# Start-up order of the first projection group: weight split, modulation rows, and the waits that release ScalarE and GpSimd

A Trainium2 kernel in raw Bass, reviewed for correctness before it was run.

## The reference

~~~python
import numpy as np
import jax
import jax.numpy as jnp
def _softmax(x, axis=-1):
    return jax.nn.softmax(x, axis=axis)
def _gelu(x):
    return jax.nn.gelu(x, approximate=True)
def _silu(x):
    return jax.nn.silu(x)
def _sigmoid(x):
    return jax.nn.sigmoid(x)
def _layernorm(x, axis=-1, eps=1e-05):
    m = jnp.mean(x, axis=axis, keepdims=True)
    v = jnp.var(x, axis=axis, keepdims=True)
    return (x - m) / jnp.sqrt(v + eps)
def _scatter_add(tgt, idx, src, axis=0):
    return tgt.at[idx].add(src)
def _segment_sum(src, seg, n):
    return jax.ops.segment_sum(src, seg, n)
kernel_name = 'mk_adaln_d1_jaxref_r4_289a54'
def setup_inputs(seed: int=0):
    np.random.seed(seed)
    _w = jnp.asarray
    def _L0_attn_setup():
        import jax, jax.numpy as jnp
        import numpy as np
        HID = 512
        HEADS = 16
        HD = HID // HEADS
        EPS = 1e-06
        def _heads(x, b, s):
            return x.reshape(b, s, HEADS, HD).transpose(0, 2, 1, 3)
        key = jax.random.key(seed)
        ks = jax.random.split(key, 9)
        s = 1.0 / np.sqrt(HID)
        return {'hidden_states': jax.random.normal(ks[0], (4, 1024, HID), jnp.float32), 'q_w': jax.random.normal(ks[1], (HID, HID), jnp.float32) * s, 'q_b': jnp.zeros((HID,), jnp.float32), 'k_w': jax.random.normal(ks[2], (HID, HID), jnp.float32) * s, 'k_b': jnp.zeros((HID,), jnp.float32), 'v_w': jax.random.normal(ks[3], (HID, HID), jnp.float32) * s, 'v_b': jnp.zeros((HID,), jnp.float32), 'o_w': jax.random.normal(ks[4], (HID, HID), jnp.float32) * s, 'o_b': jnp.zeros((HID,), jnp.float32)}
    _L0_attn_in = _L0_attn_setup()
    def _L0_ffn_setup():
        import jax, jax.numpy as jnp
        import numpy as np
        HIDDEN = 512
        INTER = 1376
        LUT_SIZE = 16
        def _ghost_linear(x, idx, lut):
            w = lut[idx]
            return jnp.einsum('bsh,oh->bso', x, w)
        key = jax.random.key(seed)
        k_x, k_lut, k_g, k_u, k_d = jax.random.split(key, 5)
        x = jax.random.normal(k_x, (2, 1024, HIDDEN), dtype=jnp.float32)
        lut = jax.random.normal(k_lut, (LUT_SIZE,), dtype=jnp.float32) * 0.02
        gate_idx = jax.random.randint(k_g, (INTER, HIDDEN), 0, LUT_SIZE, dtype=jnp.int32)
        up_idx = jax.random.randint(k_u, (INTER, HIDDEN), 0, LUT_SIZE, dtype=jnp.int32)
        down_idx = jax.random.randint(k_d, (HIDDEN, INTER), 0, LUT_SIZE, dtype=jnp.int32)
        return {'x': x, 'lut': lut, 'gate_idx': gate_idx, 'up_idx': up_idx, 'down_idx': down_idx}
    _L0_ffn_in = _L0_ffn_setup()
    _L0_c = _w((lambda *s: np.random.randn(*s).astype(np.float32) * 0.05)(2, 512))
    _L0_wmod = _w((lambda *s: np.random.randn(*s).astype(np.float32) * 0.05)(512, 6 * 512) * 512 ** (-0.5))
    _d = {'L0_attn_hidden_states': _L0_attn_in['hidden_states'], 'L0_attn_q_w': _L0_attn_in['q_w'], 'L0_attn_q_b': _L0_attn_in['q_b'], 'L0_attn_k_w': _L0_attn_in['k_w'], 'L0_attn_k_b': _L0_attn_in['k_b'], 'L0_attn_v_w': _L0_attn_in['v_w'], 'L0_attn_v_b': _L0_attn_in['v_b'], 'L0_attn_o_w': _L0_attn_in['o_w'], 'L0_attn_o_b': _L0_attn_in['o_b'], 'L0_ffn_lut': _L0_ffn_in['lut'], 'L0_ffn_gate_idx': _L0_ffn_in['gate_idx'], 'L0_ffn_up_idx': _L0_ffn_in['up_idx'], 'L0_ffn_down_idx': _L0_ffn_in['down_idx'], 'L0_c': _L0_c, 'L0_wmod': _L0_wmod}
    _x0 = _d['L0_attn_hidden_states']
    _d['L0_attn_hidden_states'] = jax.random.normal(jax.random.fold_in(jax.random.key(seed), 1), (2, 2048, 512), dtype=_x0.dtype)
    del _x0
    return _d
def reference(L0_attn_hidden_states, L0_attn_q_w, L0_attn_q_b, L0_attn_k_w, L0_attn_k_b, L0_attn_v_w, L0_attn_v_b, L0_attn_o_w, L0_attn_o_b, L0_ffn_lut, L0_ffn_gate_idx, L0_ffn_up_idx, L0_ffn_down_idx, L0_c, L0_wmod):
    def _L0_attn_ref(hidden_states, q_w, q_b, k_w, k_b, v_w, v_b, o_w, o_b):
        import jax, jax.numpy as jnp
        import numpy as np
        HID = 512
        HEADS = 16
        HD = HID // HEADS
        EPS = 1e-06
        def _heads(x, b, s):
            return x.reshape(b, s, HEADS, HD).transpose(0, 2, 1, 3)
        b, s, _ = hidden_states.shape
        q = _heads(hidden_states @ q_w.T + q_b, b, s)
        k = _heads(hidden_states @ k_w.T + k_b, b, s)
        v = _heads(hidden_states @ v_w.T + v_b, b, s)
        qp = jax.nn.elu(q) + 1.0
        kp = jax.nn.elu(k) + 1.0
        kv = jnp.einsum('bhsd,bhse->bhde', kp, v)
        z = jnp.einsum('bhsd,bhd->bhs', qp, kp.sum(axis=2))[..., None]
        attn = jnp.einsum('bhsd,bhde->bhse', qp, kv) / (z + EPS)
        out = attn.transpose(0, 2, 1, 3).reshape(b, s, HID)
        return out @ o_w.T + o_b
    def _L0_ffn_ref(x, lut, gate_idx, up_idx, down_idx):
        import jax, jax.numpy as jnp
        import numpy as np
        HIDDEN = 512
        INTER = 1376
        LUT_SIZE = 16
        def _ghost_linear(x, idx, lut):
            w = lut[idx]
            return jnp.einsum('bsh,oh->bso', x, w)
        gate = _ghost_linear(x, gate_idx, lut)
        up = _ghost_linear(x, up_idx, lut)
        h = jax.nn.silu(gate) * up
        return _ghost_linear(h, down_idx, lut)
    x = L0_attn_hidden_states
    mod = (_silu(L0_c) @ L0_wmod).reshape(L0_c.shape[0], 6, 1, -1)
    sa, ca, ga, sb, cb, gb = (mod[:, 0], mod[:, 1], mod[:, 2], mod[:, 3], mod[:, 4], mod[:, 5])
    ga = (2 * (ga >= 0) - 1) * jnp.maximum(jnp.abs(ga), 0.25)
    gb = (2 * (gb >= 0) - 1) * jnp.maximum(jnp.abs(gb), 0.25)
    h = _layernorm(x, axis=-1) * (1 + ca) + sa
    x = x + ga * _L0_attn_ref(h, L0_attn_q_w, L0_attn_q_b, L0_attn_k_w, L0_attn_k_b, L0_attn_v_w, L0_attn_v_b, L0_attn_o_w, L0_attn_o_b)
    h = _layernorm(x, axis=-1) * (1 + cb) + sb
    x = x + gb * _L0_ffn_ref(h, L0_ffn_lut, L0_ffn_gate_idx, L0_ffn_up_idx, L0_ffn_down_idx)
    return x
_drawn_inputs = setup_inputs
def setup_inputs(seed=0):
    import zlib
    import numpy as np
    out = dict(_drawn_inputs(seed))
    spreads = {'L0_attn_q_b': (0.0, 0.8),
     'L0_attn_k_b': (0.0, 0.8),
     'L0_attn_v_b': (0.0, 0.329),
     'L0_attn_o_b': (0.0, 0.312)}
    factors = {'L0_attn_q_w': 8.0, 'L0_attn_k_w': 8.0, 'L0_attn_v_w': 8.0}
    for name, (base, spread) in spreads.items():
        noise = np.random.default_rng([zlib.crc32(name.encode()), seed]).standard_normal(out[name].shape)
        drawn = base * np.exp(spread * noise) if base else spread * noise
        out[name] = jnp.asarray(drawn.astype(out[name].dtype))
    for name, factor in factors.items():
        out[name] = (out[name] * factor).astype(out[name].dtype)
    return out
~~~

## The kernel before

This version passed the check below.

Parts that the change does not touch are left out, as marked.

~~~python
from contextlib import ExitStack
import concourse.bass as bass
from concourse import mybir
ALU = mybir.AluOpType
ACT = mybir.ActivationFunctionType
AX = mybir.AxisListType
F32 = mybir.dt.float32
F16 = mybir.dt.float16
U32 = mybir.dt.uint32
I32 = mybir.dt.int32
RMAX = bass.bass_isa.ReduceOp.max
P = 128
BATCHES, SEQ, HID = 2, 2048, 512
HEADS = 16
HEAD = HID // HEADS
INTER = 1376
TABLE = 16
KC = HID // P
GROUP = 512
TILES = GROUP // P
GROUPS = BATCHES * SEQ // GROUP
PER_BATCH = SEQ // GROUP
FC = -(-INTER // P)
TAIL = INTER - (FC - 1) * P
OUTS = 2 * TILES + KC
LN_EPS = 1e-5
ATTN_EPS = 1e-6
EXPONENT, MAGNITUDE = 0x7F800000, 0x7FFFFFFF
PARTS = 3
PIECES = FC * PARTS
LOOK_0, LOOK_PAIR, LOOK_5, LOOK_6, LOOK_7 = 5, 7, 4, 2, 3
LOOK_A = LOOK_0 + 2 * LOOK_PAIR + LOOK_5 + LOOK_6 + LOOK_7
LOOK_B0 = PIECES - LOOK_A
LOOK_STEPS = [
# ... lines 35 to 41 left out
LOOK_BUFS = ("r", "b", "c", "d", "m0", "m1", "m2")
STEPS = len(LOOK_STEPS)
C_MAX, C_AMAX, C_POW, C_INV = 0, 8, 16, 24
S_K, S_V, S_Q, S_H1, S_H2, S_LUT, S_M0, S_M1 = range(8)
C_SPLIT, C_INV_K, C_INV_V, C_INV_Q, C_NEG_Q, C_INV_G, C_HID, C_INV_D, C_INV_O, C_TMP = 32, 33, 34, 35, 36, 37, 38, 39, 40, 42
def adaln_kernel(nc, x, qwT, qb, kwT, kb, vwT, vb, owT, ob, lut, gateT, upT, downT, cT, wmod, out):
    with ExitStack() as ctx:
        def sb(name, shape, dt):
            return ctx.enter_context(nc.sbuf_tensor(name, shape, dt))
        def sem(name):
            return ctx.enter_context(nc.semaphore(name))
# ... lines 53 to 113 left out
        ga_row = sb("ga_row", [P, BATCHES, HID], F32)
        gb_row = sb("gb_row", [P, BATCHES, HID], F32)
        qb_col = sb("qb_col", [P, KC], F32)
        qb_neg = sb("qb_neg", [P, KC], F32)
        at = 3 * 2 * GROUP
        ct = part(look_flat, at, F32, KC, BATCHES)
        silu_c = part(look_flat, at + 8, F32, KC, BATCHES)
        mods = part(look_flat, at + 16, F32, 4, KC, BATCHES)
        lut_f = part(look_flat, at + 48, F32, 1, TABLE)[:, 0]
        lut_s = part(look_flat, at + 64, F32, 1, TABLE)[:, 0]
        modm = sb("modm", [P, 4, KC, BATCHES], F32)
        ksq = sb("ksq", [P, BATCHES, KC], F32)
        krec = sb("krec", [P, KC], F32)
        tab = sb("tab", [P, TABLE], U32)
        tab_x = sb("tab_x", [P, TABLE // 2], U32)
        tab_h = tab[:, :].bitcast(F16).rearrange("p (k h) -> p k h", h=2)
        sc = sb("sc", [P, 44], F32)
        stats = sb("stats", [P, TILES, 6], F32)
        mv = sb("mv", [P, TILES, 2], F32)
        ve = sb("ve", [P, TILES], F32)
        rstd = sb("rstd", [P, TILES], F32)
        nmr = sb("nmr", [P, TILES], F32)
        half = sb("half", [P, TILES], F32)
        bank = [ctx.enter_context(nc.psum_tensor(f"bank{i}", [P, HID], F32)) for i in range(8)]
        kv_bank = [bank[6 + i][:, 0:2 * (P + 1)].rearrange("p (k n) -> p k n", k=2) for i in range(2)]
        qp_dram = nc.dram_tensor("qp_dram", (GROUPS, P, KC * GROUP), F32, kind="Internal").ap()
        def sems(names):
            return (sem(n) for n in names.split())
        c_in, lut_in, rows_in, idx_first, idx_rest = sems("c_in lut_in rows_in idx_first idx_rest")
        raw_in = [sem(f"raw{n}_in") for n in "kvq"]
        mod_in = [sem(f"mod{m}_in") for m in range(6)]
        ow_in = [sem("ow0_in"), sem("ow1_in")]
        consts, silu_done, rep_done, cols_done, rows_done, rows_read = sems(
            "consts silu_done rep_done cols_done rows_done rows_read")
        maxed, reduced, dve_step, pool_step, h1_ready, q_ready, obga_ready, w_split = sems(
            "maxed reduced dve_step pool_step h1_ready q_ready obga_ready w_split")
        att_done, attT_done, attT_read, m_done, m_read, m_ready = sems(
            "att_done attT_done attT_read m_done m_read m_ready")
        x_in = [sem("x_in0"), sem("x_in1")]
        stats_raw, stats_done, ve_done, rstd_done, nmr_done, xn_done = sems(
            "stats_raw stats_done ve_done rstd_done nmr_done xn_done")
        xT_done, h_f_done, h_done, proj_done = sems("xT_done h_f_done h_done proj_done")
        k_read, k_biased, k_neg, k_pos, k_act, kp_done, v_read = sems(
            "k_read k_biased k_neg k_pos k_act kp_done v_read")
        q_neg, q_read, q_act, qp_done, qp_out = sems("q_neg q_read q_act qp_done qp_out")
        kv_done, kv_read = sems("kv_done kv_read")
        look, looked = sems("look looked")
        waited = sem("waited")
        q0_in, q_in, qs_done, z_done, z_read, rec_done, qn_f_done, qn_hi_done, qn_done = sems(
            "q0_in q_in qs_done z_done z_read rec_done qn_f_done qn_hi_done qn_done")
        o_done, xob_done, x1_done, stats2_raw, stats2_done, ve2_done, rstd2_done, nmr2_done, xn2_done = sems(
            "o_done xob_done x1_done stats2_raw stats2_done ve2_done rstd2_done nmr2_done xn2_done")
        x2T_done, h2_f_done, h2_done = sems("x2T_done h2_f_done h2_done")
        gate_done, up_done, silu_g_done, hid_f_done, hid_hi_done, hid_done, down_done = sems(
            "gate_done up_done silu_g_done hid_f_done hid_hi_done hid_done down_done")
        y_read, y_done = sems("y_read y_done")
        stored = [sem("stored0"), sem("stored1")]
        last_sum, last_stored = sems("last_sum last_stored")
        block = ctx.enter_context(nc.Block())
        xv = x.rearrange("b (g t p) d -> (b g) p t d", t=TILES, p=P)
        ov = out.rearrange("b (g t p) d -> (b g) p t d", t=TILES, p=P)
        def chunked(w, k=KC):
            return w.rearrange("(k p) n -> p k n", k=k)
        def flat(v):
            return v.rearrange("p k n -> p (k n)")
        def c1(i):
            return sc[:, bass.ds(i, 1)]
        def rows_of(j):
            return P if j < FC - 1 else TAIL
        def last_use(j):
            return j - 1 if j >= 2 else -j
        def wait_apart(eng, s, n):
            eng.wait_ge(s, n)
            eng.sem_inc(waited, 1)
        def run(extra, at):
            for piece in extra.get(at, ()):
                piece()
        XN_SLOT, XT_SLOT, M_LATE = 3, 5, 1
        ROW_BANK, COL_BANK = (4, 5, 0, 1), (7, 0)
        def primed(eng, pairs):
            for s, n in pairs:
                eng.sem_inc(s, n)
        @block.sync
        def _(sp):
# ... lines 198 to 207 left out
            sp.dma_start(raw[1], chunked(vwT)).then_inc(raw_in[1], 16)
            for row, src in ((kb_row[:], kb), (vb_row[:], vb), (obga[:, 0], ob), (obga[:, 1], ob)):
                sp.dma_start(row, src.partition_broadcast(P)).then_inc(rows_in, 16)
            sp.dma_start(qb_col[:], qb).then_inc(rows_in, 16)
            sp.dma_start(raw[2], chunked(qwT)).then_inc(raw_in[2], 16)
            load_mod(5)
# ... lines 214 to 216 left out
            def load_indices(j, s):
# ... lines 218 to 220 left out
                sp.dma_start(ffn_idx[0:m, j, 2].rearrange("p k n -> p (k n)"), downT[j * P:j * P + m, :]).then_inc(s, 16)
            sp.wait_ge(w_split, 2)
            load_indices(0, idx_first)
            load_indices(1, idx_first)
            sp.wait_ge(w_split, 3)
            for j in (2, 3):
                load_indices(j, idx_rest)
            sp.wait_ge(rows_done, 4)
            sp.wait_ge(cols_done, 2)
            for j in range(4, FC):
                if j == FC - 1:
                    sp.wait_ge(consts, 2)
                load_indices(j, idx_rest)
            def stage_a(g, par, load):
                if load:
                    sp.wait_ge(xT_done, 4 * g + 4)
                    sp.dma_start(xg[:, par], xv[g + 2]).then_inc(x_in[par], 16)
                sp.wait_ge(qp_done, 4 * g + 8)
                sp.dma_start(qp_dram[g], flat(qp[:])).then_inc(qp_out, 16)
            stage_a(0, 0, True)
            with sp.Fori(0, 2) as pair:
                for par in (1, 0):
                    stage_a(2 * pair + (2 - par), par, True)
            stage_a(5, 1, True)
            sp.wait_ge(looked, 1)
            sp.dma_start(owt[0], chunked(owT)).then_inc(ow_in[0], 16)
            sp.wait_ge(xT_done, 4 * 6 + 4)
            sp.dma_start(xg[:, 0], xv[0]).then_inc(x_in[0], 16)
            stage_a(6, 0, False)
            sp.wait_ge(proj_done, OUTS * 7 + 2 * OUTS)
            sp.wait_ge(qp_out, 16 + 16)
            sp.dma_start(flat(q0), qp_dram[0]).then_inc(q0_in, 16)
            stage_a(7, 1, False)
            sp.wait_ge(qp_out, 16 * 8 + 16)
            sp.dma_start(flat(qp[:]), qp_dram[1]).then_inc(q_in, 16)
# ... lines 256 to 284 left out
        def _(pool):
# ... lines 286 to 288 left out
            def link(ins):
                step[0] += 1
                ins.then_inc(pool_step, 1)
                pool.wait_ge(pool_step, step[0])
            link(pool.memset(ident[:], 0.0))
            link(pool.affine_select(out=ident[:], in_=ident[:], compare_op=ALU.not_equal, fill=1.0, base=0,
# ... lines 295 to 301 left out
            def all_max(n, count):
                pool.wait_ge(maxed, count)
                pool.partition_all_reduce(c1(C_AMAX + n), c1(C_MAX + n), P, RMAX).then_inc(reduced, 1)
                pool.wait_ge(reduced, count)
            def norm(n, ready, s_ve, s_rstd, s_nmr):
                wait_apart(pool, ready, 4 * n + 4)
# ... lines 308 to 329 left out
            def qp_sum(g, c):
                pool.wait_ge(q_act, 4 * g + c + 1)
                pool.tensor_tensor(qp[:, c], q_e, qp[:, c], ALU.add).then_inc(qp_done, 1)
            def stage_a(g, par, more, extra={}, late=0):
                for o in range(OUTS):
                    if o < 2 * TILES and o % 2 == 0:
# ... lines 336 to 344 left out
                    run(extra, o)
            def qn_lo(n, c):
                k = 4 * n + c + 1
                pool.wait_ge(qn_hi_done, k)
                pool.tensor_tensor(qn[:, 1, c], qn_f[:, c % 2], qn[:, 0, c], ALU.subtract).then_inc(qn_done, 1)
            def xob(n, par):
                wait_apart(pool, x_in[par], 64 + 16 * (n // 2 + 1))
                wait_apart(pool, obga_ready, n // PER_BATCH + 1)
                for t in range(TILES):
                    pool.tensor_tensor(xg[:, par, t], xg[:, par, t], obga[:, n // PER_BATCH], ALU.add).then_inc(xob_done, 1)
            def xn_b(n, par, rows):
                norm(n, stats2_done, ve2_done, rstd2_done, nmr2_done)
                wait_apart(pool, x2T_done, 4 * n + 4)
                for t in range(TILES):
                    pool.tensor_scalar(rows[:, t], xg[:, par, t], rstd[:, t:t + 1], nmr[:, t:t + 1],
                                       ALU.mult, ALU.add).then_inc(xn2_done, 1)
            def h_lo_b(n, par, c):
                pool.wait_ge(h2_f_done, 4 * n + c + 5)
                pool.tensor_tensor(h[:, par, 1, c], h_f[:, c % 2], h[:, par, 0, c], ALU.subtract).then_inc(h2_done, 1)
            all_max(S_LUT, 1)
            norm(0, stats_done, ve_done, rstd_done, nmr_done)
            all_max(S_K, 2)
            all_max(S_H1, 3)
            all_max(S_V, 4)
            for c in range(KC):
                h_lo_a(0, 0, c)
            pool.wait_ge(h_done, 8)
            all_max(S_Q, 5)
            def h2_max():
                pool.wait_ge(xn_done, 4 * 1 + 4)
                all_max(S_H2, 6)
            def clear_tail():
                pool.wait_ge(cols_done, 2)
                pool.memset(w_ffn[:, (FC - 1) * PARTS * GROUP:PIECES * GROUP], 0).then_inc(consts, 1)
            stage_a(0, 0, True, {4: [h2_max, clear_tail]})
            with pool.Fori(0, 2) as pair:
                for par in (1, 0):
                    stage_a(2 * pair + (2 - par), par, True)
            stage_a(5, 1, True)
            def m0_max():
                pool.wait_ge(xn_done, 4 * 7 + 4)
                pool.wait_ge(kp_done, 4 * 6 + 3 + 4)
                pool.wait_ge(k_biased, 4 * 6 + 4)
                all_max(S_M0, 7)
            stage_a(6, 0, True, {6: [m0_max]}, M_LATE)
            stage_a(7, 1, False, {2: [lambda: xob(0, 0)], 5: [lambda: qn_lo(0, 0)], 6: [lambda: qn_lo(0, 1)],
                                  8: [lambda: qn_lo(0, 2)], 9: [lambda: qn_lo(0, 3)]})
            xn_b(0, 0, xg[:, 1])
            for c in range(KC):
                h_lo_b(0, 0, c)
            def hid_lo(g, j):
                m, i = rows_of(j), j % 2
                pool.wait_ge(hid_hi_done, FC * g + j + 1)
                pool.tensor_tensor(hid[0:m, i, 1], hid_f[0:m, i], hid[0:m, i, 0], ALU.subtract).then_inc(hid_done, 1)
            def stage_b(g, par, more, load, extra={}):
                n, np = g + 1, 1 - par
                before = {1: [lambda: qn_lo(n, 0)], 2: [lambda: qn_lo(n, 1)], 3: [lambda: qn_lo(n, 2), lambda: xob(n, np)],
                          4: [lambda: qn_lo(n, 3)], 9: [lambda: h_lo_b(n, np, 1)], 10: [lambda: h_lo_b(n, np, 3)]}
                after = {6: [lambda: xn_b(n, np, xn2)], 8: [lambda: h_lo_b(n, np, 0)], 9: [lambda: h_lo_b(n, np, 2)]}
                for j in range(FC):
                    if more:
                        run(before, j)
                    hid_lo(g, j)
                    if more:
                        run(after, j)
                    run(extra, j)
                for t in range(TILES):
                    pool.wait_ge(y_read, 4 * g + t + 5)
                    pool.tensor_tensor(xg[:, par, t], xg[:, par, t], y_t[:, t % 2], ALU.add).then_inc(y_done, 1)
# ... lines 414 to 424 left out
        def _(act):
# ... lines 426 to 445 left out
            def k_out(g, t):
                act.wait_ge(proj_done, OUTS * g + 2 * t + 1 + 2 * OUTS)
                act.wait_ge(k_pos, 4 * g + t + 4)
                act.activation(k_t, bank[2 + 2 * t % 4][:], ACT.Copy, scale=c1(C_INV_K)).then_inc(k_read, 1)
            def k_acts(g, t):
                act.wait_ge(k_biased, 4 * g + t + 1)
# ... lines 452 to 457 left out
            def q_acts(g, c):
# ... lines 459 to 466 left out
                act.activation(q_e, q_e, ACT.Exp, scale=-1.0).then_inc(q_act, 1)
            def stage_a(g, par, more, extra={}, late=0):
                for o in range(OUTS):
                    if o < 2 * TILES and o % 2 == 0:
# ... lines 471 to 479 left out
            def qs_all(n, q, s, count):
                act.wait_ge(s, count)
                for c in range(KC):
                    act.activation(q[:, c], q[:, c], ACT.Copy,
                                   scale=ksq[:, bass.ds(n // PER_BATCH, 1), c]).then_inc(qs_done, 1)
            def den(n, c):
                k = 4 * n + c + 1
                act.wait_ge(z_done, k)
                act.wait_ge(qn_done, k + 2)
                act.activation(qn_f[:, c % 2], bank[c % 2][:], ACT.Copy, bias=ATTN_EPS / SEQ).then_inc(z_read, 1)
            def qn_hi(n, c):
                act.wait_ge(qn_f_done, 4 * n + c + 1)
                if c == 0:
                    act.wait_ge(o_done, 4 * n + 4)
                act.activation(qn[:, 0, c], qn_f[:, c % 2], ACT.Copy).then_inc(qn_hi_done, 1)
            def h_b(n, par, c):
                b = n // PER_BATCH
                act.wait_ge(x2T_done, 4 * n + c + 5)
                act.wait_ge(h2_done, 4 * n + c + 3)
                if c == 0:
                    act.wait_ge(up_done, FC * n + FC)
                h_chunk(par, c, h2_f_done, modm[:, 2, c, bass.ds(b, 1)], modm[:, 3, c, bass.ds(b, 1)])
            def row_out(i):
                act.wait_ge(rows_done, i + 1)
                act.activation((ga_row, gb_row)[i // 2][:, i % 2], bank[ROW_BANK[i]][:], ACT.Copy).then_inc(rows_read, 1)
            act.wait_ge(nmr_done, 4)
            for t in range(TILES):
                act.activation(xg[:, 0, t], xg[:, 0, t], ACT.Identity, bias=nmr[:, t:t + 1],
                               scale=rstd[:, t:t + 1]).then_inc(xn_done, 1)
            act.wait_ge(h1_ready, 1)
            for c in range(KC):
                h_a(0, 0, c)
            row_out(0)
            row_out(1)
            act.wait_ge(q_ready, 1)
            stage_a(0, 0, True, {2: [lambda: row_out(2)], 3: [lambda: row_out(3)]})
            with act.Fori(0, 2) as pair:
                for par in (1, 0):
                    stage_a(2 * pair + (2 - par), par, True)
            stage_a(5, 1, True)
            stage_a(6, 0, True, late=M_LATE)
            stage_a(7, 1, False, {1: [lambda: qs_all(0, q0, q0_in, 16)], 2: [lambda: den(0, 0), lambda: den(0, 1)],
                                  5: [lambda: qn_hi(0, 0), lambda: den(0, 2)],
                                  6: [lambda: qn_hi(0, 1), lambda: den(0, 3)], 7: [lambda: qn_hi(0, 2)],
                                  9: [lambda: qn_hi(0, 3)]})
            for c in range(KC):
                h_b(0, 0, c)
            def silu_gate(g, j):
                m = rows_of(j)
                act.wait_ge(gate_done, FC * g + j + 1)
                act.wait_ge(hid_f_done, FC * g + FC + last_use(j))
                act.activation(silu_g[0:m, j % 2], bank[6][0:m], ACT.Silu, scale=c1(C_INV_G)[0:m]).then_inc(silu_g_done, 1)
            def hid_hi(g, j):
                m, i = rows_of(j), j % 2
                act.wait_ge(hid_f_done, FC * g + j + 1 + FC)
                act.wait_ge(down_done, FC * g + FC + last_use(j))
                act.activation(hid[0:m, i, 0], hid_f[0:m, i], ACT.Copy).then_inc(hid_hi_done, 1)
            def stage_b(g, par, more, load):
                n, np = g + 1, 1 - par
                before = {0: [lambda: den(n, 0)], 1: [lambda: qn_hi(n, 0), lambda: den(n, 1)],
                          2: [lambda: qn_hi(n, 1), lambda: den(n, 2)], 3: [lambda: qn_hi(n, 2), lambda: den(n, 3)],
                          4: [lambda: qn_hi(n, 3)], 8: [lambda: h_b(n, np, 0)], 9: [lambda: h_b(n, np, 2)]}
                after = {8: [lambda: h_b(n, np, 1)], 9: [lambda: h_b(n, np, 3)]}
                for j in range(FC):
                    silu_gate(g, j)
                    if more:
                        run(before, j)
                    hid_hi(g, j)
                    if more:
                        run(after, j)
# ... lines 550 to 560 left out
        def _(dve):
            primed(dve, ((kv_read, 2), (look, STEPS), (hid_f_done, FC), (y_read, 4)))
            step = [0]
            def link(ins):
                step[0] += 1
                ins.then_inc(dve_step, 1)
                dve.wait_ge(dve_step, step[0])
            def pow2(n):
                link(dve.tensor_scalar(c1(C_TMP), c1(C_AMAX + n), 1e-30, None, ALU.max))
# ... lines 570 to 573 left out
            def absmax(src, n):
                axis = {1: AX.X, 2: AX.XY, 3: AX.XYZ}[len(src.shape) - 1]
                dve.tensor_reduce(c1(C_MAX + n), src, axis, ALU.max, apply_absolute_value=True).then_inc(maxed, 1)
            def weight(i, n, count, col):
                dve.wait_ge(reduced, count)
                pow2(n)
                link(dve.tensor_scalar(c1(C_SPLIT), c1(C_INV + n), 2.0 ** 13, None, ALU.mult))
                link(dve.tensor_scalar(flat(whi[:, i]), flat(raw[i]), c1(C_SPLIT), None, ALU.mult))
                dve.scalar_tensor_tensor(flat(wlo[:, i]), flat(raw[i]), c1(C_SPLIT), flat(whi[:, i]),
                                         ALU.mult, ALU.subtract).then_inc(w_split, 1)
                if n != S_K:
                    inverse(col, n)
            def inverse(col, n):
# ... lines 587 to 591 left out
                absmax(mods[:, s:s + 2], n)
            def mod_scale(s, n):
                pow2(n)
                link(dve.tensor_scalar(c1(C_SPLIT), c1(C_INV + n), 2.0 ** 8, None, ALU.mult))
                link(dve.tensor_scalar(modm[:, s:s + 2].rearrange("p a b c -> p (a b c)"),
                                       mods[:, s:s + 2].rearrange("p a b c -> p (a b c)"), c1(C_SPLIT), None, ALU.mult))
            def stats_a(n, par):
                dve.wait_ge(x_in[par], 16 * (n // 2 + 1))
                dve.wait_ge(nmr_done, 2 * n + 2)
                for t in range(TILES):
                    dve.bn_stats(stats[:, t], xg[:, par, t]).then_inc(stats_raw, 1)
                for t in range(TILES):
                    wait_apart(dve, stats_raw, 4 * n + t + 1)
                    dve.bn_aggr(mv[:, t], stats[:, t]).then_inc(stats_done, 1)
            dve.wait_ge(lut_in, 16)
            absmax(lut_f, S_LUT)
            for b in range(BATCHES):
                dve.memset(kv[:, b].rearrange("p k n -> p (k n)"), 0.0).then_inc(dve_step, 1)
                step[0] += 1
            dve.wait_ge(silu_done, 1)
            for b in range(BATCHES):
                for k in range(KC):
                    dve.tensor_copy(silu_cr[:, k, b], silu_c[:, k, b:b + 1].to_broadcast([P, P])).then_inc(rep_done, 1)
            dve.wait_ge(reduced, 1)
            pow2(S_LUT)
            link(dve.tensor_scalar(c1(C_SPLIT), c1(C_INV + S_LUT), 2.0 ** 13, None, ALU.mult))
            link(dve.tensor_scalar(lut_s, lut_f, c1(C_SPLIT), None, ALU.mult))
            link(dve.tensor_copy(tab_h[:, :, 0], lut_s))
            link(dve.tensor_tensor(tab_h[:, :, 1], lut_s, tab_h[:, :, 0], ALU.subtract))
            pairs = tab[:, :].rearrange("p (j b) -> p j b", b=2)
            link(dve.tensor_tensor(tab_x[:], pairs[:, :, 0], pairs[:, :, 1], ALU.bitwise_xor))
            stats_a(0, 0)
            dve.wait_ge(raw_in[0], 16)
            absmax(raw[0], S_K)
            dve.wait_ge(cols_done, 1)
            mod_columns(0, S_H1)
            weight(0, S_K, 2, C_INV_K)
            dve.wait_ge(reduced, 3)
            mod_scale(0, S_H1)
            inverse(C_INV_K, S_K)
            dve.sem_inc(h1_ready, 1)
            dve.wait_ge(raw_in[1], 16)
            absmax(raw[1], S_V)
            weight(1, S_V, 4, C_INV_V)
            dve.wait_ge(raw_in[2], 16)
            absmax(raw[2], S_Q)
            weight(2, S_Q, 5, C_INV_Q)
            link(dve.tensor_scalar(c1(C_NEG_Q), c1(C_INV_Q), -1.0, None, ALU.mult))
            dve.wait_ge(rows_in, 5 * 16)
            link(dve.tensor_scalar(qb_neg[:], qb_col[:], -1.0, None, ALU.mult))
            dve.sem_inc(q_ready, 1)
            def h2_columns():
                dve.wait_ge(cols_done, 2)
                mod_columns(2, S_H2)
            def h2_scales():
                dve.wait_ge(reduced, 6)
                mod_scale(2, S_H2)
                e_l, e_h, r_l, r_h = c1(C_POW + S_LUT), c1(C_POW + S_H2), c1(C_INV + S_LUT), c1(C_INV + S_H2)
                link(dve.scalar_tensor_tensor(c1(C_INV_G), e_l, 2.0 ** -23, e_h, ALU.mult, ALU.mult))
                link(dve.scalar_tensor_tensor(c1(C_HID), r_l, 2.0 ** -34, r_h, ALU.mult, ALU.mult))
                link(dve.tensor_tensor(c1(C_TMP), e_l, e_h, ALU.mult))
                link(dve.tensor_tensor(c1(C_TMP + 1), c1(C_TMP), c1(C_TMP), ALU.mult))
                link(dve.scalar_tensor_tensor(c1(C_INV_D), c1(C_TMP + 1), 2.0 ** -5, e_l, ALU.mult, ALU.mult))
            def clamp(row, temps):
                sign, size = (temps[:, i].bitcast(U32) for i in range(2))
                link(dve.tensor_scalar(sign.bitcast(F32), row, 0.0, None, ALU.is_ge))
                link(dve.tensor_scalar(size, row.bitcast(U32), MAGNITUDE, None, ALU.bitwise_and))
                link(dve.tensor_scalar(sign.bitcast(F32), sign.bitcast(F32), 2.0, -1.0, ALU.mult, ALU.add))
                link(dve.scalar_tensor_tensor(row, size.bitcast(F32), 0.25, sign.bitcast(F32), ALU.max, ALU.mult))
            def look_step(p, wide, i, done):
                kind, dst, a, b, need = LOOK_STEPS[i]
                words = w_ffn[:, bass.ds(p * GROUP, GROUP * (2 if wide else 1))]
                def buf(k):
                    k = LOOK_BUFS.index(k)
                    return look_wide[k] if wide else look_buf[:, k]
                if done + need:
                    dve.wait_ge(look, done + need)
                if kind == "bit":
                    ins = dve.tensor_scalar(buf(dst), words, a, None, ALU.bitwise_and)
# ... lines 671 to 691 left out
            def kv_sum(g):
                dve.wait_ge(kv_done, 4 * g + 8)
                for i in range(2):
                    acc = kv[:, g // PER_BATCH, 2 * i:2 * i + 2]
                    dve.wait_ge(kv_read, 2 * g + i + 1)
                    dve.tensor_tensor(acc, acc, kv_bank[i], ALU.add).then_inc(kv_read, 1)
            def stage_a(g, par, more, look=None, extra={}):
                if more:
                    stats_a(g + 1, 1 - par)
# ... lines 701 to 707 left out
            def m_att(b):
# ... lines 709 to 711 left out
                for c in range(KC):
                    a = kv[:, b, c, 0:P]
                    link(dve.scalar_tensor_tensor(a, a, krec[:, c:c + 1], vb_row[:, c * P:(c + 1) * P], ALU.mult, ALU.add))
                    link(dve.tensor_tensor(a, a, same_head[:], ALU.mult))
                dve.sem_inc(att_done, 1)
            def m_attT(b):
                dve.wait_ge(attT_done, b + 1)
# ... lines 719 to 725 left out
            def m_scale(b):
                dve.wait_ge(reduced, 7 + b)
                pow2(S_M0 + b)
                link(dve.tensor_scalar(c1(C_SPLIT), c1(C_INV + S_M0 + b), 2.0 ** 13, None, ALU.mult))
# ... lines 730 to 735 left out
            def o_bias(b):
                link(dve.tensor_tensor(obga[:, b], obga[:, b], ga_row[:, b], ALU.mult))
                dve.sem_inc(obga_ready, 1)
            def qn_full(n, q, c):
                k = 4 * n + c + 1
# ... lines 741 to 758 left out
            pair_steps = -(-LOOK_PAIR // 2) * STEPS
            stage_a(0, 0, True, (in_twos(0, LOOK_0), STEPS, 0, OUTS), {3: [h2_columns], 5: [h2_scales]})
            steps_0 = -(-LOOK_0 // 2) * STEPS
            dve.wait_ge(look, steps_0)
            dve.sem_inc(look, pair_steps - steps_0)
            dve.wait_ge(idx_rest, (FC - 2) * 3 * 16)
            with dve.Fori(0, 2) as pair:
                units = in_twos(LOOK_PAIR * pair + LOOK_0, LOOK_PAIR)
                for par in (1, 0):
                    stage_a(2 * pair + (2 - par), par, True, (units, pair_steps, (1 - par) * OUTS, 2 * OUTS))
            dve.wait_ge(rows_read, 4)
            stage_a(5, 1, True, (in_twos(LOOK_0 + 2 * LOOK_PAIR, LOOK_5), pair_steps, 0, OUTS),
                    {0: [lambda: clamp(ga_row[:, 0], hid_f)], 6: [lambda: m_att(0)], 11: [lambda: m_attT(0)]})
            dve.wait_ge(look, LOOK_5 // 2 * STEPS)
            dve.sem_inc(looked, 1)
            first_6 = LOOK_A - LOOK_7 - LOOK_6
            stage_a(6, 0, True, ([(first_6 + p, False) for p in range(LOOK_6)], LOOK_5 // 2 * STEPS, 0, OUTS),
                    {3: [lambda: m_out(0, 0), lambda: m_out(0, 1)],
                     4: [lambda: m_out(0, 2), lambda: m_out(0, 3)], 5: [lambda: m_max(0)], 6: [lambda: o_bias(0)],
                     8: [lambda: m_scale(0)], 9: [lambda: m_cut(0, 0)], 10: [lambda: m_cut(0, 1)], 11: [lambda: m_cut(0, 2)]})
            def look_7(*shares):
                for share in shares:
                    lookup([(first_6 + LOOK_6 + p, False) for p in range(LOOK_7)], LOOK_6 * STEPS, share, OUTS)
            stage_a(7, 1, False, extra={
                0: [lambda: m_cut(0, 3), lambda: dve.sem_inc(m_ready, 1), lambda: look_7(0, 1)], 1: [lambda: look_7(2)],
                2: [lambda: qn_full(0, q0, 0)], 3: [lambda: look_7(3)], 4: [lambda: qn_full(0, q0, 1)],
                5: [lambda: look_7(4)], 6: [lambda: qn_full(0, q0, 2)], 8: [lambda: qn_full(0, q0, 3)],
# ... lines 786 to 788 left out
            dve.wait_ge(look, 2 * STEPS)
            dve.sem_inc(looked, 1)
            look_7(*range(OUTS * 2 // 3, OUTS))
            def hid_full(g, j):
# ... lines 793 to 806 left out
            def stage_b(g, par, more, load, looks=False, extra={}, early={}):
# ... lines 808 to 811 left out
                for j in range(FC):
# ... lines 813 to 819 left out
                    if looks and j < FC - 2:
                        look_b(j)
                        if j == 5:
                            dve.wait_ge(look, (LOOK_B0 - PARTS) * STEPS)
                            dve.sem_inc(looked, 1)
                        if j == FC - 3:
                            dve.wait_ge(look, LOOK_B0 * STEPS)
                            dve.sem_inc(looked, 1)
                if more:
                    dve.wait_ge(down_done, FC * g + 2 * FC)
# ... lines 830 to 836 left out
            stage_b(1, 1, True, True, extra={
                2: [lambda: m_att(1)], 6: [lambda: m_attT(1)], 7: [lambda: m_out(1, 2), lambda: m_out(1, 3), lambda: m_max(1)],
                8: [lambda: m_scale(1)], 9: [lambda: m_cut(1, 0), lambda: m_cut(1, 1)],
                10: [lambda: m_cut(1, 2), lambda: m_cut(1, 3), lambda: dve.sem_inc(m_ready, 1)]},
                early={7: [lambda: m_out(1, 0), lambda: m_out(1, 1)]})
            with dve.Fori(0, 2) as pair:
# ... lines 843 to 847 left out
        def _(pe):
# ... lines 849 to 885 left out
            def kv_a(g, t):
# ... lines 887 to 895 left out
                last.then_inc(kv_done, 1)
            def stage_a(g, par, more, extra={}, late=0, first=False):
                for o in range(OUTS):
                    if first and o in (0, 1, 2 * TILES):
                        pe.wait_ge(w_split, min(o + 1, 3))
                    out_a(g, par, o)
                    if first and o == 3:
                        pe.wait_ge(maxed, 3)
                    if o in (3, 5, 7, 9):
                        kv_a(g, (o - 3) // 2)
# ... lines 906 to 944 left out
                pairs = [((qn[:, 0, c, t * P:(t + 1) * P], qn[:, 1, c, t * P:(t + 1) * P]),
                          (m_split[:, b * KC + c, 0], m_split[:, b * KC + c, 1])) for c in range(KC)]
                three(bank[t % 2][:], pairs).then_inc(o_done, 1)
            def t_piece(n, rows, c):
                if c == 0:
                    pe.wait_ge(xn2_done, 4 * n + 4)
                if c < 2:
                    pe.wait_ge(x1_done, 4 * n + 3 + c)
                else:
                    pe.wait_ge(h2_f_done, 4 * n + c + 3)
                turn(rows, c, x2T_done)
            def columns(slot, s):
                pe.wait_ge(mod_in[s], 16)
                for c in range(KC):
                    at = (slot % 2 * KC + c) * BATCHES
                    for k in range(KC):
                        last = pe.matmul(bank[COL_BANK[slot // 2]][:, at:at + BATCHES], mod_raw[s][:, k, c * P:(c + 1) * P], silu_c[:, k],
                                         start=(k == 0), stop=(k == KC - 1), skip_group_check=True)
                if slot % 2:
                    last.then_inc(cols_done, 1)
            def row(i, s):
                pe.wait_ge(mod_in[s], 16)
                for k in range(KC):
                    last = pe.matmul(bank[ROW_BANK[i]][:], silu_cr[:, k, i % 2], mod_raw[s][:, k],
                                     start=(k == 0), stop=(k == KC - 1))
                last.then_inc(rows_done, 1)
            pe.wait_ge(silu_done, 1)
            columns(0, 1)
            columns(1, 0)
            pe.wait_ge(pool_step, 3 + P // HEAD)
            xT_a(0, 0, 0)
            xT_a(0, 0, 1)
            pe.wait_ge(rep_done, BATCHES * KC)
            row(0, 2)
            row(1, 2)
            xT_a(0, 0, 2)
            xT_a(0, 0, 3)
            def row_b(b):
                pe.wait_ge(h_f_done, 4 + 3 + b)
                row(2 + b, 5)
            def columns_b():
                pe.wait_ge(rows_read, 3)
                columns(2, 4)
            stage_a(0, 0, True, {0: [lambda: row_b(0)], 1: [lambda: row_b(1), lambda: pe.wait_ge(rows_read, 2)], 2: [columns_b], 3: [lambda: columns(3, 3)],
                                 4: [lambda: pe.wait_ge(maxed, 6), lambda: pe.wait_ge(rows_read, 4)]}, first=True)
            with pe.Fori(0, 2) as pair:
                for par in (1, 0):
                    stage_a(2 * pair + (2 - par), par, True)
            stage_a(5, 1, True, {10: [lambda: m_turn(0)]})
            stage_a(6, 0, True, {3: [lambda: m_prod(0, 0), lambda: m_prod(0, 1)],
                                 4: [lambda: m_prod(0, 2), lambda: m_prod(0, 3)], 5: [lambda: pe.wait_ge(m_read, KC)]}, M_LATE)
            stage_a(7, 1, False, {0: [lambda: pe.wait_ge(h_f_done, 4 * 8 + 4)],
                                  2: [lambda: z_piece(0, q0, 0), lambda: z_piece(0, q0, 1)],
                                  4: [lambda: z_piece(0, q0, 2)], 6: [lambda: z_piece(0, q0, 3)],
                                  9: [lambda: o_piece(0, 0)], 10: [lambda: o_piece(0, 1)],
                                  11: [lambda: o_piece(0, 2), lambda: o_piece(0, 3)]})
            for c in range(KC):
                t_piece(0, xg[:, 1], c)
            def gate_up(g, par, j, w, dst):
                m = rows_of(j)
                pairs = [((ffn[:, j, w, k, 0:m, 0], ffn[:, j, w, k, 0:m, 1]), (h[:, par, 0, k], h[:, par, 1, k]))
                         for k in range(KC)]
                return three(dst[0:m], pairs)
            def gate(g, par, j):
                if j == 0:
                    pe.wait_ge(h2_done, 4 * g + 8)
                pe.wait_ge(silu_g_done, FC * g + j + 1)
                gate_up(g, par, j, 0, bank[6]).then_inc(gate_done, 1)
            def up(g, par, j):
                pe.wait_ge(hid_f_done, FC * g + FC + j)
                gate_up(g, par, j, 1, bank[7]).then_inc(up_done, 1)
            def down(g, j, tilewise=False):
# ... lines 1017 to 1066 left out
_INS = ["x", "qwT", "qb", "kwT", "kb", "vwT", "vb", "owT", "ob", "lut", "gateT", "upT", "downT", "cT", "wmod"]
def kernel(**inputs):
# ... lines 1069 to 1085 left out
    for name in _INS:
        arrays[f"in_{name}"] = laid[name]
        args.append(nc.dram_tensor(f"in_{name}", laid[name].shape, _mybir.dt.from_np(laid[name].dtype),
                                   kind="ExternalInput").ap())
    args.append(nc.dram_tensor("out_0", laid["x"].shape, _mybir.dt.float32, kind="ExternalOutput").ap())
# ... lines 1091 to 1094 left out
~~~

## The change

The change shortens the lead-in to the first stage-A group. ScalarE no longer waits for all three projection weights before its first output. It starts on K at once, takes a new `v_ready` before V and waits on `q_ready` only before Q, while GpSimd waits for the bias rows itself. VectorE splits the K weight before it turns to the modulation columns, and TensorE finishes the first group's transposes before the second gate row.

~~~diff
--- before.py
+++ after.py
@@ -144,10 +144,10 @@
         mod_in = [sem(f"mod{m}_in") for m in range(6)]
         ow_in = [sem("ow0_in"), sem("ow1_in")]
         consts, silu_done, rep_done, cols_done, rows_done, rows_read = sems(
             "consts silu_done rep_done cols_done rows_done rows_read")
-        maxed, reduced, dve_step, pool_step, h1_ready, q_ready, obga_ready, w_split = sems(
-            "maxed reduced dve_step pool_step h1_ready q_ready obga_ready w_split")
+        maxed, reduced, dve_step, pool_step, h1_ready, v_ready, q_ready, obga_ready, w_split = sems(
+            "maxed reduced dve_step pool_step h1_ready v_ready q_ready obga_ready w_split")
         att_done, attT_done, attT_read, m_done, m_read, m_ready = sems(
             "att_done attT_done attT_read m_done m_read m_ready")
         x_in = [sem("x_in0"), sem("x_in1")]
         stats_raw, stats_done, ve_done, rstd_done, nmr_done, xn_done = sems(
@@ -375,8 +375,9 @@
                 all_max(S_H2, 6)
             def clear_tail():
                 pool.wait_ge(cols_done, 2)
                 pool.memset(w_ffn[:, (FC - 1) * PARTS * GROUP:PIECES * GROUP], 0).then_inc(consts, 1)
+            pool.wait_ge(rows_in, 5 * 16)
             stage_a(0, 0, True, {4: [h2_max, clear_tail]})
             with pool.Fori(0, 2) as pair:
                 for par in (1, 0):
                     stage_a(2 * pair + (2 - par), par, True)
@@ -510,10 +511,10 @@
             for c in range(KC):
                 h_a(0, 0, c)
             row_out(0)
             row_out(1)
-            act.wait_ge(q_ready, 1)
-            stage_a(0, 0, True, {2: [lambda: row_out(2)], 3: [lambda: row_out(3)]})
+            stage_a(0, 0, True, {0: [lambda: act.wait_ge(v_ready, 1)], 2: [lambda: row_out(2)], 3: [lambda: row_out(3)],
+                                 6: [lambda: act.wait_ge(q_ready, 1)]})
             with act.Fori(0, 2) as pair:
                 for par in (1, 0):
                     stage_a(2 * pair + (2 - par), par, True)
             stage_a(5, 1, True)
@@ -622,18 +623,19 @@
             link(dve.tensor_tensor(tab_x[:], pairs[:, :, 0], pairs[:, :, 1], ALU.bitwise_xor))
             stats_a(0, 0)
             dve.wait_ge(raw_in[0], 16)
             absmax(raw[0], S_K)
+            weight(0, S_K, 2, C_INV_K)
             dve.wait_ge(cols_done, 1)
             mod_columns(0, S_H1)
-            weight(0, S_K, 2, C_INV_K)
             dve.wait_ge(reduced, 3)
             mod_scale(0, S_H1)
             inverse(C_INV_K, S_K)
             dve.sem_inc(h1_ready, 1)
             dve.wait_ge(raw_in[1], 16)
             absmax(raw[1], S_V)
             weight(1, S_V, 4, C_INV_V)
+            dve.sem_inc(v_ready, 1)
             dve.wait_ge(raw_in[2], 16)
             absmax(raw[2], S_Q)
             weight(2, S_Q, 5, C_INV_Q)
             link(dve.tensor_scalar(c1(C_NEG_Q), c1(C_INV_Q), -1.0, None, ALU.mult))
@@ -975,11 +977,11 @@
             xT_a(0, 0, 0)
             xT_a(0, 0, 1)
             pe.wait_ge(rep_done, BATCHES * KC)
             row(0, 2)
-            row(1, 2)
             xT_a(0, 0, 2)
             xT_a(0, 0, 3)
+            row(1, 2)
             def row_b(b):
                 pe.wait_ge(h_f_done, 4 + 3 + b)
                 row(2 + b, 5)
             def columns_b():
~~~

## The check

The check is the build for the chip, then a run in the instruction-level simulator with its race detector on. The run must end, and the outputs must be finite and agree with the reference within bounds. The ways it can end:

A. it passes
B. a data race: two accesses to the same memory (SBUF, PSUM or DRAM) that nothing orders, a PSUM bank conflict among them
C. a semaphore race: a wait that different increments can meet, or an increment or clear that is not ordered with a wait and can change what the wait sees
D. deadlock or hang: instructions wait on each other for ever, whether the build finds the cycle, the simulator stops, or the run times out
E. NaN or inf turns up in an output or on the way
F. wrong values: finite, but they differ from the reference by more than the check allows
G. a read of memory that was never written or still holds another tile's data, or an access out of bounds
H. the build refuses the kernel: no space, an operand or instruction that the hardware rules do not allow, or a check of the builder such as low-precision accumulation
I. the chip stops the program with an error

## The review, before the run

The main risk is ordering that the old `act.wait_ge(q_ready, 1)` supplied by transitivity. The checks below rebuild each such edge.

**C_INV_K, read by `k_out` at o = 0.** DVE runs `inverse(C_INV_K, S_K)` and then `dve.sem_inc(h1_ready, 1)`. ACT takes `act.wait_ge(h1_ready, 1)` before `h_a(0, 0, c)`, so the edge exists without `q_ready`. It needs `inverse` to wait for its own write. Its body is not shown, but `C_NEG_Q` is computed from `C_INV_Q` directly after `weight(2, …)`, so an unlinked `inverse` would already have failed there.

**C_INV_V at o = 1.** `weight(1, …)` ends in `inverse`, then comes `sem_inc(v_ready, 1)`. ACT waits at extra 0, which precedes o = 1 wherever `run` sits in the loop body. There is one increment and one wait.

**C_INV_Q, C_NEG_Q, qb_neg, qb_col.** The Q outputs are o = 8 to 11, and `q_ready` is taken at o = 6. Safe.

**kb_row.** The bias add that raises `k_biased` appears to be on GpSimd, since `m0_max` drains it there. It used to be ordered through ACT's wait on `q_ready`, because DVE waits on `rows_in` before raising that. The added `pool.wait_ge(rows_in, 5 * 16)` restores the edge. Exactly five DMAs of 16 feed the semaphore, so 80 can only mean that all have landed. `vb_row` and `obga` are first used on DVE, or after it, and DVE has its own wait.

**Weights on PE.** `pe.wait_ge(w_split, min(o + 1, 3))` at o = 0, 1 and 8 was already explicit, so PE never depended on ACT here. SP's waits for 2 and 3 still mean V and Q are split.

**DVE reorder.** `maxed` still counts LUT 1, K 2, H1 3, V 4, Q 5, H2 6, and GpSimd reduces in that order. `weight(0)` needs `reduced` 2, which needs only `maxed` 2 and `norm(0)`, both fed earlier. With `S_K` it skips `inverse`, so it does not need H1's power, and `inverse(C_INV_K, …)` still follows `mod_scale(0, S_H1)`. `C_SPLIT` is rewritten only after `reduced` 3, which follows the `wlo` read on the same engine.

**Bank 7.** `columns(0)` and `columns(1)` are read by `mod_columns`. PE's `wait_ge(maxed, 3)` before the first `kv_a` still means that read is over.

**PE reorder.** `row(1, 2)` writes bank 5. The transposes appear to use banks 0 and 1, as the `h_f_done` wait in `row_b` suggests. The projections use banks 2 to 5. Bank 4 at o = 2 and bank 5 at o = 3 come after `pe.wait_ge(rows_read, 2)` at extra 1. `rows_done` still rises in row order, so `row_out(0)` and `row_out(1)` read the right banks.

**Deadlock.** Transposes 2 and 3 need the first `h_a` chunks, hence `h1_ready`, which does not need row 1. ACT's `row_out(1)` follows all four `h_a`, whose transposes precede row 1. `v_ready` and `q_ready` need `reduced` 4 and 5, `h_done` 8 and loads. None needs ACT past its set-up. GpSimd already waits for `raw[2]`'s maximum before the new wait, and the row DMAs are issued ahead of `raw[2]`.

**Buffers.** ACT and GpSimd may now write K and V tiles while DVE splits V and Q. The raw weights seem to share `w_ffn` with the first four index blocks (24 KiB each), as SP's `w_split` waits indicate, and not the K or V tiles. H for group 1 needs statistics that DVE makes after `q_ready`.

**Build and numerics.** The `sems` unpacking has nine names on both sides. About 100 semaphores are used of the 256 on the core, of which some are reserved. Arithmetic is unchanged.

The place that deserves the least trust is ACT's early K and V work overlapping DVE's set-up, because the aliases of `k_t` and the V tile are in lines not shown.

A 86%, B 6%, C 2%, D 2%, E 1%, F 1%, G 1%, H 1%, I 0%.

Forecast: A

## The result

The version passed the check.

## Which parts matter

Each of these was run through the same check:

- the change without its part at lines 379 to 379 (from `stage_a(0, 0, True, {4: [h2_max, clear_tail]})`) of the kernel before: passed the check
- the change without its part at lines 514 to 515 (from `act.wait_ge(q_ready, 1)`) of the kernel before: passed the check

## Why

The whole change passed, so every access it moved is ordered well enough for the race detector on the simulated run. Two reduced versions also passed. The rest is read from the code.

**ScalarE released early.** The old `act.wait_ge(q_ready, 1)` covered all three inverse scales at once. K's scale is now covered by `h1_ready`, because DVE runs `inverse(C_INV_K, S_K)` before `dve.sem_inc(h1_ready, 1)` and ACT waits on it before its first `h_a`. V's is covered by `v_ready`, raised after `weight(1, S_V, 4, C_INV_V)`. Q's is covered by `q_ready`, taken at o = 6, while the Q outputs are o = 8 to 11.

With the old ACT gate put back and the rest of the change kept, the check also passed. The DVE and PE reorders therefore hold under the old gate as well.

**No cycle from the early release.** DVE raises `v_ready` and `q_ready` after `reduced` 4 and 5. GpSimd reaches `all_max(S_Q, 5)` after `pool.wait_ge(h_done, 8)`. Of ACT's work, that needs nothing later than its first four `h_a`, which stand before ACT's `stage_a` in code order. Nothing DVE needs before `q_ready` lies beyond ACT's waits at o = 0 and o = 6.

**DVE order.** `weight(0, S_K, 2, C_INV_K)` now runs before `mod_columns(0, S_H1)`. It needs `reduced` 2, which follows `maxed` 2 and the group-0 statistics, and DVE issues both of those earlier. The order of `maxed` stays LUT, K, H1, V, Q, H2, so each `all_max` count still names the same maximum. The line `if n != S_K:` keeps K's `inverse` out of `weight`. Without that line it would run before `mod_scale(0, S_H1)`. Whether that would give a wrong scale depends on the body of `inverse` (not run).

**PE order.** `row(1, 2)` now follows the last two transposes, which appear to need ACT's first `h_a` but not row 1 (the body of `xT_a` is not shown). ACT's `row_out(1)` waits for `rows_done` 2 and comes after all four `h_a`. In PE's code `row(1, 2)` still stands before `pe.wait_ge(rows_read, 2)` at extra 1, which guards banks 4 and 5 before o = 2 and o = 3.

One step further would go wrong, and not by a hang at that wait (not run). Suppose `row(1, 2)` stood after that wait. `rows_done` is only a count, and `row_b(0)` at extra 0 raises it too, so it would reach 2 without row 1. ACT's `row_out(1)` would then be released and copy bank 5 before row 1 is written there.

**The bias rows.** `pool.wait_ge(rows_in, 5 * 16)` states directly that all five row loads have landed, since 80 needs every increment. The version without this line passed too, so the check does not depend on it.

The evidence does not say why. Some other wait may cover the row. GpSimd may not read a row this early. Or the detector may accept that the rows were issued on SP before `raw[2]`, whose maximum GpSimd has already awaited.

Also unsettled are the relation of ACT's early K and V tiles to memory DVE is still reading, beyond the fact that no race was reported, and whether the change saves any time.

## On a chip

The pass without `pool.wait_ge(rows_in, 5 * 16)` does not show that the wait can be dropped on a chip. The Trainium skill's "DMA: Bandwidth & Descriptors" says that completion is not FIFO per issuing engine, so the order of issue alone does not prove that the bias rows had landed when `raw[2]` had. Whether any reader depends on that here is not shown.

## The review in hindsight

The forecast was right. The deciding step was rebuilding, one by one, the orderings that `q_ready` had given: K through `h1_ready`, V through `v_ready`, Q at o = 6. The deadlock paragraph then showed that nothing DVE needs lies behind ACT's new waits.

One step is not supported by the runs: "The added `pool.wait_ge(rows_in, 5 * 16)` restores the edge." It treated the edge as lost without the line. The version without it passed, so for the race detector on the simulated run the edge was not lost. A possible explanation was already in the deadlock paragraph, that GpSimd waits for `raw[2]`'s maximum and the row loads are issued ahead of it. The review used this only to rule out a hang and did not ask what it orders. The place it trusted least, ACT's early K and V work, raised no race.

## What to carry to other kernels

When a wait that stood for several conditions is split or moved later, list every value it ordered, on other engines too, and find for each the wait that now stands before its first use. When work moves later on one engine, check that it still comes before that engine's own wait for the work's consumer, and before any other work that raises the same counting semaphore. A run that passes without a wait does not prove the wait needless: DMA completions are not FIFO per issuing engine, so issue order on a queue alone does not show that a load has landed.
